# Four-deep raw kernel ring sharing its last slot with the output weights, and a spaced schedule for splitting the moving fields

A Trainium2 kernel in raw Bass, reviewed for correctness before it was run.

## The reference

~~~python
import numpy as np
import jax
import jax.numpy as jnp
def _softmax(x, axis=-1):
    return jax.nn.softmax(x, axis=axis)
def _gelu(x):
    return jax.nn.gelu(x, approximate=True)
def _silu(x):
    return jax.nn.silu(x)
def _sigmoid(x):
    return jax.nn.sigmoid(x)
def _layernorm(x, axis=-1, eps=1e-05):
    m = jnp.mean(x, axis=axis, keepdims=True)
    v = jnp.var(x, axis=axis, keepdims=True)
    return (x - m) / jnp.sqrt(v + eps)
def _scatter_add(tgt, idx, src, axis=0):
    return tgt.at[idx].add(src)
def _segment_sum(src, seg, n):
    return jax.ops.segment_sum(src, seg, n)
kernel_name = 'mk_rec_standalone_d1_rec_r8_bad525'
def setup_inputs(seed: int=0):
    np.random.seed(seed)
    _w = jnp.asarray
    def _rec_inputs():
        import jax
        import jax.numpy as jnp
        _rk = jax.random.key(seed)
        r_feat_emb = -0.000292821 + 1.00034 * jax.random.normal(jax.random.fold_in(_rk, 1), (2048, 32, 64), jnp.float32)
        return r_feat_emb
    r_feat_emb = _rec_inputs()
    def _L0_rec_setup():
        import jax, jax.numpy as jnp
        import numpy as np
        EMB_DIM = 64
        NUM_FIELDS = 32
        NUM_PAIRS = NUM_FIELDS * (NUM_FIELDS - 1) // 2
        D1 = 256
        BATCH = 256
        key = jax.random.key(seed)
        k1, k2, k3 = jax.random.split(key, 3)
        feat_emb = jax.random.normal(k1, (BATCH, NUM_FIELDS, EMB_DIM), dtype=jnp.float32)
        lim_k = float(np.sqrt(6.0 / (EMB_DIM + EMB_DIM)))
        kernel = jax.random.uniform(k2, (EMB_DIM, NUM_PAIRS, EMB_DIM), minval=-lim_k, maxval=lim_k, dtype=jnp.float32)
        lim_w = float(np.sqrt(6.0 / (NUM_PAIRS + D1)))
        W = jax.random.uniform(k3, (D1, NUM_PAIRS), minval=-lim_w, maxval=lim_w, dtype=jnp.float32)
        b = jnp.zeros((D1,), dtype=jnp.float32)
        return {'feat_emb': feat_emb, 'kernel': kernel, 'W': W, 'b': b}
    _L0_rec_all = _L0_rec_setup()
    _L0_rec_in = {k: v for k, v in _L0_rec_all.items() if k in ('kernel', 'W', 'b')}
    del _L0_rec_all
    return {'r_feat_emb': r_feat_emb, 'L0_rec_kernel': _L0_rec_in['kernel'], 'L0_rec_W': _L0_rec_in['W'], 'L0_rec_b': _L0_rec_in['b']}
def reference(r_feat_emb, L0_rec_kernel, L0_rec_W, L0_rec_b):
    import jax
    import jax.numpy as jnp
    def _L0_rec_ref(feat_emb, kernel, W, b):
        import jax, jax.numpy as jnp
        import numpy as np
        EMB_DIM = 64
        NUM_FIELDS = 32
        NUM_PAIRS = NUM_FIELDS * (NUM_FIELDS - 1) // 2
        D1 = 256
        BATCH = 256
        num_fields = feat_emb.shape[1]
        rows, cols = np.triu_indices(num_fields, k=1)
        p = feat_emb[:, rows, :]
        q = feat_emb[:, cols, :]
        pij = jnp.einsum('bpe,dpe,bpd->bp', p, kernel, q)
        return pij @ W.T + b
    y = _L0_rec_ref(r_feat_emb, L0_rec_kernel, L0_rec_W, L0_rec_b)
    return y
_drawn_inputs = setup_inputs
def setup_inputs(seed=0):
    import zlib
    import numpy as np
    out = dict(_drawn_inputs(seed))
    spreads = {'L0_rec_b': (0.0, 0.728)}
    factors = {}
    for name, (base, spread) in spreads.items():
        noise = np.random.default_rng([zlib.crc32(name.encode()), seed]).standard_normal(out[name].shape)
        drawn = base * np.exp(spread * noise) if base else spread * noise
        out[name] = jnp.asarray(drawn.astype(out[name].dtype))
    for name, factor in factors.items():
        out[name] = (out[name] * factor).astype(out[name].dtype)
    return out
~~~

## The kernel before

This version passed the check below.

~~~python
from contextlib import ExitStack
import concourse.bass as bass
import numpy as np
from concourse import mybir
F32 = mybir.dt.float32
F32R = mybir.dt.float32r
ALU = mybir.AluOpType
ACT = mybir.ActivationFunctionType
BATCH, FIELDS, EMB, OUT = 2048, 32, 64, 256
PAIRS = FIELDS * (FIELDS - 1) // 2
COLS = 512
TILES = BATCH // COLS
QUADS = FIELDS // 4
MOVING_SLOTS = 12
TERM_RING = 3
PRODUCT_RING = 16
PAIR_RING = 4
GROUP = 4
WEIGHT_RING = 4
RAW_RING = 3
SUM_GROUP = 4
SUM_LAG = 3
UNFOLDED = (14, 28)
PER_BANK = 32
def plan_units():
    units = []
    def quads(v):
        for u in range(v):
            units.extend([("quad", u, 4 * v + t) for t in range(4)])
    quads(4)
    quads(3)
    units += [("ab", 4, None), ("ab", 3, None), ("cc", 4, 3), ("ab", 5, None)]
    quads(5)
    quads(2)
    units += [("ab", 2, None), ("cc", 5, 2), ("ab", 6, None), ("ab", 0, None)]
    quads(6)
    quads(1)
    units += [("ab", 1, None), ("cc", 6, 1), ("ab", 7, None), ("cc", 0, 7)]
    quads(7)
    return units
UNITS = plan_units()
N = len(UNITS)
GROUPS = N // GROUP
SUM_GROUPS = N // SUM_GROUP
BANKS = -(-N // PER_BANK)
MOVING_FIELDS = [(16, 8, 4), (17, 9, 5), (18, 10, 6), (19, 11, 7), (12, 24, 28), (13, 25), (14, 26),
                 (15, 27), (20, 2), (21, 1, 29), (22, 30), (23, 3, 31)]
PAIR_QUADS = [4, 3, 5, 2, 6, 0, 1, 7]
TERM_SLOT = [n % TERM_RING for n in range(N - 1)] + [(N - 3) % TERM_RING]
PRODUCT_SLOT = [n % PRODUCT_RING for n in range(N)]
WEIGHT_SLOT = [g % WEIGHT_RING for g in range(GROUPS)]
def free_after(slots, n):
    before = [m for m in range(len(slots)) if slots[m] == slots[n] and m < n]
    return before[-1] + 1 if before else max(m for m in range(len(slots)) if slots[m] == slots[n]) + 1 - len(slots)
def sums_after(n):
    if n % SUM_GROUP < SUM_GROUP - 1:
        return []
    g = n // SUM_GROUP
    if g < SUM_LAG:
        return {0: [SUM_GROUPS - 2], 1: [SUM_GROUPS - 1], 2: []}[g] if EARLY else [g - SUM_LAG + SUM_GROUPS]
    return [g - SUM_LAG, g - SUM_LAG + 1] if EARLY and g == SUM_GROUPS - 1 else [g - SUM_LAG]
EARLY = SUM_GROUPS * SUM_GROUP % PRODUCT_RING != 0
def chunk_fields(unit, c):
    kind, v, w = unit
    if kind == "quad":
        return (w,)
    if kind == "ab":
        return ((4 * v + 3,), (4 * v + 1, 4 * v + 3))[c]
    return (4 * (v, w)[c] + 2,)
def fields_of(unit):
    return chunk_fields(unit, 0) + chunk_fields(unit, 1)
FIRST_USE = {j: min(n for n in range(N) if j in fields_of(UNITS[n])) for j in range(1, FIELDS)}
LAST_USE = {j: max(n for n in range(N) if j in fields_of(UNITS[n])) for j in range(1, FIELDS)}
QUAD_USES = [[n for n in range(N) if UNITS[n][:2] == ("quad", u)] for u in range(QUADS - 1)]
PAIR_USES = [[n for n in range(N) if UNITS[n][0] != "quad" and v in UNITS[n][1:]] for v in PAIR_QUADS]
def pair_index(i, j):
    return i * (FIELDS - 1) - i * (i - 1) // 2 + j - i - 1
def unit_pairs(unit):
    kind, v, w = unit
    if kind == "quad":
        return [(4 * v + t, w) for t in range(4)]
    if kind == "ab":
        return [(4 * v, 4 * v + 3), (4 * v + 1, 4 * v + 3), (4 * v + 2, 4 * v + 3), (4 * v, 4 * v + 1)]
    return [(4 * q + t, 4 * q + 2) for q in (v, w) for t in range(2)]
def chunk_columns(unit, c):
    pairs = [pair_index(i, j) for i, j in unit_pairs(unit)]
    if unit[0] == "quad":
        return [(pair, 32 * c + e) for pair in pairs for e in range(32)]
    return [(pair, e) for pair in pairs[2 * c:2 * c + 2] for e in range(EMB)]
SEL_WIDTH = 60
def selectors():
    sel = np.zeros((128, 3, SEL_WIDTH), np.float32)
    for t in range(4):
        sel[32 * t:32 * t + 32, 0, 28 + t] = 1
    for t in range(2):
        sel[64 * t:64 * t + 64, 1, 28 + t] = 1
        sel[64 * t:64 * t + 64, 2, 30 + t] = 1
    return sel
def row_of(n):
    return n // PER_BANK, n % 4, 4 * (n % PER_BANK // 4)
def pair_slots():
    slots = np.full((BANKS, 128), -1)
    for n, unit in enumerate(UNITS):
        k, q, r = row_of(n)
        slots[k, 32 * q + r:32 * q + r + 4] = [pair_index(i, j) for i, j in unit_pairs(unit)]
    return slots
LOADS = sorted(range(FIELDS // 2), key=lambda p: min(FIRST_USE[j] for j in (2 * p, 2 * p + 1) if j))
MADE = [j for p in LOADS for j in (2 * p, 2 * p + 1) if j]
RANK = {j: n for n, j in enumerate(MADE)}
def fields_in(p):
    return [j for j in (2 * p, 2 * p + 1) if j]
def moving_slot(j):
    return next(s for s, fields in enumerate(MOVING_FIELDS) if j in fields)
def slot_free(j):
    fields = MOVING_FIELDS[moving_slot(j)]
    at = fields.index(j)
    return LAST_USE[fields[at - 1]] + 1 - (0 if at else N)
CUT = N - 16
LEAD = 12
NEEDED = {j: min(FIRST_USE[i] for i in fields_in(j // 2)) for j in MADE}
DUE = {j: max(max(slot_free(i), NEEDED[i] - LEAD) for i in MADE[:RANK[j] + 1]) for j in MADE}
def in_window(due):
    return (due, 0) if due < CUT else (due - N, 1)
QUAD_GROUPS = [g for g in range(SUM_GROUPS) if UNITS[SUM_GROUP * g][0] == "quad"]
FOLDED = [g for g in QUAD_GROUPS if g not in UNFOLDED]
FOLDED_FIRST = [g for g in FOLDED if g >= 25 or g % 2]
def split_by_vector(g):
    return g < 3 or g % 4 == 0
def bass_pair_interactions(nc, x, x_quads, x_pairs, k, wt, bias, sel, out):
    with ExitStack() as ctx:
        def sb(name, shape, dt=F32):
            return ctx.enter_context(nc.sbuf_tensor(name, shape, dt))
        def sem(name):
            return ctx.enter_context(nc.semaphore(name))
        weights = sb("weights", [128, WEIGHT_RING, GROUP * 256], F32R)
        raw_k = sb("raw_k", [128, RAW_RING, GROUP * 256])
        raw_x = sb("raw_x", [128, 2, 2, COLS])
        moving = sb("moving", [128, MOVING_SLOTS, 2, COLS], F32R)
        quad_x = sb("quad_x", [128, QUADS - 1, 2, COLS])
        pair_x = sb("pair_x", [128, PAIR_RING, 2, COLS])
        products = sb("products", [128, PRODUCT_RING, 2, COLS])
        pair_sums = sb("pair_sums", [128, BANKS, COLS])
        wt_sb = sb("wt_sb", [128, BANKS, OUT])
        bias_sb = sb("bias_sb", [128, 2])
        sel_sb = sb("sel_sb", [128, 3, SEL_WIDTH])
        y_sb = sb("y_sb", [128, COLS])
        split_k = nc.dram_tensor("split_k", [GROUPS, 128, GROUP * 256], F32).ap()
        terms = [ctx.enter_context(nc.psum_tensor(f"terms{i}", [128, 2, COLS], F32)) for i in range(TERM_RING)]
        sums = ctx.enter_context(nc.psum_tensor("sums", [128, COLS], F32))
        y_ps = ctx.enter_context(nc.psum_tensor("y_ps", [128, COLS], F32))
        consts_landed = sem("consts_landed")
        raw_k_landed = [sem(f"raw_k_landed{i}") for i in range(RAW_RING)]
        raw_x_landed = [sem(f"raw_x_landed{i}") for i in range(2)]
        weights_landed = [sem(f"weights_landed{i}") for i in range(WEIGHT_RING)]
        split_stored = [sem(f"split_stored{i}") for i in range(WEIGHT_RING)]
        quad_x_landed = [sem(f"quad_x_landed{i}") for i in range(QUADS - 1)]
        pair_x_landed = [sem(f"pair_x_landed{i}") for i in range(PAIR_RING)]
        weights_rounded = sem("weights_rounded")
        weights_split = sem("weights_split")
        weights_split_dve = sem("weights_split_dve")
        highs_ready = sem("highs_ready")
        lows_ready = sem("lows_ready")
        terms_ready = sem("terms_ready")
        products_ready = sem("products_ready")
        folds_ready = sem("folds_ready")
        groups_summed = sem("groups_summed")
        sums_ready = sem("sums_ready")
        sums_saved = sem("sums_saved")
        y_ready = sem("y_ready")
        y_saved = sem("y_saved")
        y_stored = sem("y_stored")
        def wait(eng, s, tile, per_tile, more):
            if isinstance(tile, int):
                if per_tile * tile + more > 0:
                    eng.wait_ge(s, per_tile * tile + more)
            else:
                eng.wait_ge(s, tile * per_tile + more)
        def wait_split(eng, g):
            mine = sum(split_by_vector(f) == split_by_vector(g) for f in range(g + 1))
            eng.wait_ge(weights_split_dve if split_by_vector(g) else weights_split, mine)
        def wait_folded(eng, tile, g):
            if isinstance(tile, int) and tile == 0:
                eng.wait_ge(folds_ready, FOLDED_FIRST.index(g) + 1)
            else:
                wait(eng, folds_ready, tile, len(FOLDED), len(FOLDED_FIRST) - len(FOLDED) + FOLDED.index(g) + 1)
        def each_tile(eng, one_tile):
            one_tile(0, True)
            with eng.Fori(1, TILES) as tile:
                one_tile(tile, False)
        block = ctx.enter_context(nc.Block())
        @block.sync
        def _(sp):
            def one_tile(tile, first):
                todo = []
                for g in range(GROUPS):
                    raw_due = {0: -N, 1: -9, 2: -8, 3: -7}.get(g, GROUP * (g - 5) + 2)
                    todo.append((raw_due if first else GROUP * free_after(WEIGHT_SLOT, g), 2, "k", g))
                for n, p in enumerate(LOADS):
                    if first and n < 2:
                        due = (-N + 1, -10)[n]
                    else:
                        due = max(DUE[max(1, 2 * p)] - 4, DUE[fields_in(LOADS[n - 2])[-1]] - (0 if n > 1 else N))
                    todo.append((due, 4, "x", n))
                for u in range(QUADS - 1):
                    todo.append((QUAD_USES[u][0] - 16 + 2 * u if first else QUAD_USES[u][-1] + 1 - N, 1, "quad", u))
                for a in range(QUADS):
                    todo.append((PAIR_USES[a][0] - 16, 1, "pair", a))
                for _, _, kind, a in sorted(todo):
                    if kind == "k" and first:
                        if a >= RAW_RING:
                            wait_split(sp, a - RAW_RING)
                        for h in range(2):
                            sp.dma_start(raw_k[64 * h:64 * h + 64, a % RAW_RING, :], k[a]).then_inc(raw_k_landed[a % RAW_RING], 16)
                    elif kind == "k":
                        sp.wait_ge(split_stored[a % WEIGHT_RING], 16 * WEIGHT_SLOT.count(a % WEIGHT_RING))
                        wait(sp, terms_ready, tile, N, GROUP * free_after(WEIGHT_SLOT, a))
                        sp.dma_start(weights[:, a % WEIGHT_RING, :].bitcast(F32), split_k[a]).then_inc(weights_landed[a % WEIGHT_RING], 16)
                    elif kind == "x":
                        at = (tile * FIELDS + 2 * LOADS[a]) * EMB * COLS
                        source = x[at:at + 2 * EMB * COLS] if first else x[bass.ds(sp.snap(at), 2 * EMB * COLS)]
                        last = fields_in(LOADS[a - 2])[-1]
                        wait(sp, lows_ready, tile, len(MADE), RANK[last] + 1 - (0 if a > 1 else len(MADE)))
                        for h in range(2):
                            sp.dma_start(raw_x[64 * h:64 * h + 64, a % 2], source.rearrange("(f e b) -> e f b", f=2, b=COLS)
                                         ).then_inc(raw_x_landed[a % 2], 16)
                    elif kind == "quad":
                        wait(sp, products_ready, tile, N, QUAD_USES[a][-1] + 1 - N)
                        sp.dma_start(quad_x[:, a], x_quads[tile, a]).then_inc(quad_x_landed[a], 16)
                    else:
                        at = (tile * QUADS + PAIR_QUADS[a]) * 256 * COLS
                        source = x_pairs[at:at + 256 * COLS] if first else x_pairs[bass.ds(sp.snap(at), 256 * COLS)]
                        wait(sp, products_ready, tile, N, PAIR_USES[a - PAIR_RING][-1] + 1 - (0 if a >= PAIR_RING else N))
                        sp.dma_start(pair_x[:, a % PAIR_RING], source.rearrange("(p m b) -> p m b", m=2, b=COLS)
                                     ).then_inc(pair_x_landed[a % PAIR_RING], 16)
            each_tile(sp, one_tile)
        @block.tensor
        def _(pe):
            def sum_group(tile, g):
                if isinstance(tile, int) and tile == 0 and g == 0:
                    pe.wait_ge(consts_landed, 48)
                group = range(SUM_GROUP * g, SUM_GROUP * (g + 1))
                if SUM_GROUP * g % PER_BANK == 0:
                    wait(pe, sums_saved, tile, BANKS, SUM_GROUP * g // PER_BANK)
                if g in (FOLDED_FIRST if isinstance(tile, int) and tile == 0 else FOLDED):
                    wait_folded(pe, tile, g)
                    chunks = [0]
                else:
                    wait(pe, products_ready, tile, N, SUM_GROUP * (g + 1))
                    chunks = [0, 1]
                for c in chunks:
                    for n in group:
                        _, q, r = row_of(n)
                        s = 0 if UNITS[n][0] == "quad" else 1 + c
                        last = pe.matmul(sums[32 * q:32 * q + 32, :], sel_sb[:, s, 28 - r:60 - r],
                                         products[:, PRODUCT_SLOT[n], c, :], start=c == 0 and n % PER_BANK < 4,
                                         stop=False, tile_position=(0, 32 * q), skip_group_check=True)
                last.then_inc(groups_summed, 1)
            def y_part(tile, h, k):
                if h == 0 and k == 0:
                    wait(pe, sums_saved, tile, BANKS, BANKS)
                if k == 0:
                    wait(pe, y_saved, tile, 2, h)
                mm = pe.matmul(y_ps[:, :], wt_sb[:, k, 128 * h:128 * h + 128], pair_sums[:, k, :],
                               start=k == 0, stop=k == BANKS - 1)
                if k == BANKS - 1:
                    mm.then_inc(y_ready, 1)
            def one_tile(tile, first):
                for n, unit in enumerate(UNITS):
                    if n % GROUP == 0:
                        g = n // GROUP
                        if first:
                            wait_split(pe, g)
                        else:
                            per = WEIGHT_SLOT.count(g % WEIGHT_RING)
                            wait(pe, weights_landed[g % WEIGHT_RING], tile, 16 * per, 16 * (g // WEIGHT_RING + 1 - per))
                    new = [j for j in FIRST_USE if FIRST_USE[j] == n]
                    if new:
                        wait(pe, lows_ready, tile, len(MADE), max(RANK[j] for j in new) + 1)
                    wait(pe, products_ready, tile, N, free_after(TERM_SLOT, n))
                    for c in range(2):
                        at = 256 * (n % GROUP) + 128 * c
                        for j, rows in zip(chunk_fields(unit, c), (128, 64)):
                            for part in range(2):
                                mm = pe.matmul(terms[TERM_SLOT[n]][0:rows, c, :], weights[:, n // GROUP % WEIGHT_RING, at:at + rows],
                                               moving[:, moving_slot(j), part, :], start=part == 0, stop=part == 1)
                    mm.then_inc(terms_ready, 1)
                    for g in sums_after(n):
                        if g <= n // SUM_GROUP:
                            sum_group(tile, g)
                        elif not first:
                            sum_group(tile - 1, g)
                    if not first and n in Y_AT:
                        y_part(tile - 1, *Y_AT[n])
            each_tile(pe, one_tile)
            for g in range(SUM_GROUPS - 2, SUM_GROUPS):
                sum_group(TILES - 1, g)
            for h in range(2):
                for k in range(BANKS):
                    y_part(TILES - 1, h, k)
        @block.vector
        def _(dve):
            def low_k(g):
                dve.wait_ge(weights_rounded, g + 1)
                w = weights[64:128, g % WEIGHT_RING, :]
                nc.vector.tensor_tensor(w, raw_k[64:128, g % RAW_RING, :], w.bitcast(F32), ALU.subtract).then_inc(weights_split_dve, 1)
            def one_tile(tile, first):
                for n, (kind, u, w) in enumerate(UNITS):
                    for g in range(GROUPS):
                        if first and split_by_vector(g) and n == max(0, g, GROUP * (g - 3) + 2):
                            low_k(g)
                    if kind == "quad" and n == QUAD_USES[u][0]:
                        wait(dve, quad_x_landed[u], tile, 16, 16)
                    for a, v in enumerate(PAIR_QUADS):
                        if PAIR_USES[a][0] == n:
                            per = QUADS // PAIR_RING
                            wait(dve, pair_x_landed[a % PAIR_RING], tile, 16 * per, 16 * (a // PAIR_RING + 1))
                    wait(dve, groups_summed, tile, SUM_GROUPS, -(-free_after(PRODUCT_SLOT, n) // SUM_GROUP))
                    wait(dve, terms_ready, tile, N, n + 1)
                    if kind == "quad":
                        xi = quad_x[:, u]
                    elif kind == "ab":
                        xi = pair_x[:, PAIR_QUADS.index(u) % PAIR_RING]
                    else:
                        lo, hi = sorted(PAIR_QUADS.index(v) % PAIR_RING for v in (u, w))
                        xi = pair_x[:, lo:hi + 1:hi - lo, 0, :]
                    nc.vector.tensor_tensor(products[:, PRODUCT_SLOT[n]], terms[TERM_SLOT[n]][:, :, :], xi,
                                            ALU.mult).then_inc(products_ready, 1)
            each_tile(dve, one_tile)
        @block.gpsimd
        def _(pool):
            def low(tile, j):
                wait(pool, highs_ready, tile, len(MADE), RANK[j] + 1)
                at = moving_slot(j)
                nc.gpsimd.tensor_tensor(moving[:, at, 1, :], raw_x[:, LOADS.index(j // 2) % 2, j % 2, :],
                                        moving[:, at, 0, :].bitcast(F32), ALU.subtract).then_inc(lows_ready, 1)
            def low_k(g, lows, folds):
                wait(pool, lows_ready, 0, 0, lows)
                wait(pool, folds_ready, 0, 0, folds)
                pool.wait_ge(weights_rounded, g + 1)
                w = weights[64:128, g % WEIGHT_RING, :]
                nc.gpsimd.tensor_tensor(w, raw_k[64:128, g % RAW_RING, :], w.bitcast(F32), ALU.subtract).then_inc(weights_split, 1)
                wait_split(pool, g)
            def fold(tile, g):
                wait(pool, products_ready, tile, N, SUM_GROUP * (g + 1))
                at = PRODUCT_SLOT[SUM_GROUP * g]
                z = products[:, at:at + SUM_GROUP]
                nc.gpsimd.tensor_tensor(z[:, :, 0, :], z[:, :, 0, :], z[:, :, 1, :], ALU.add).then_inc(folds_ready, 1)
            def one_tile(tile, first):
                todo = [(*in_window(DUE[j]), "low", RANK[j]) for j in MADE]
                todo += [(*in_window(SUM_GROUP * (g + 1) + 1), "fold", g) for g in (FOLDED_FIRST if first else FOLDED)]
                if first:
                    todo += [(GROUP * (g - 3) + 1, 0, "low_k", g) for g in range(GROUPS) if not split_by_vector(g)]
                lows = folds = 0
                for _, back, kind, a in sorted(todo):
                    if kind == "low_k":
                        low_k(a, lows, folds)
                    elif kind == "low":
                        low(tile, MADE[a])
                        lows += 1
                    elif not (first and back):
                        fold(tile - back, a)
                        folds += 1
            each_tile(pool, one_tile)
            for g in FOLDED:
                if in_window(SUM_GROUP * (g + 1) + 1)[1]:
                    fold(TILES - 1, g)
        @block.scalar
        def _(act):
            def high(tile, j):
                at = LOADS.index(j // 2)
                per = len(LOADS) // 2
                wait(act, raw_x_landed[at % 2], tile, 32 * per, 32 * (at // 2 + 1))
                wait(act, terms_ready, tile, N, slot_free(j))
                nc.scalar.copy(moving[:, moving_slot(j), 0, :], raw_x[:, at % 2, j % 2, :]).then_inc(highs_ready, 1)
            def round_k(g):
                act.wait_ge(raw_k_landed[g % RAW_RING], 32 * (g // RAW_RING + 1))
                if g >= WEIGHT_RING:
                    act.wait_ge(terms_ready, GROUP * (g - WEIGHT_RING + 1))
                    act.wait_ge(split_stored[g % WEIGHT_RING], 16 * (g // WEIGHT_RING))
                nc.scalar.copy(weights[:, g % WEIGHT_RING, :], raw_k[:, g % RAW_RING, :]).then_inc(weights_rounded, 1)
            def save_sums(tile, k):
                wait(act, groups_summed, tile, SUM_GROUPS, min((k + 1) * PER_BANK // SUM_GROUP, SUM_GROUPS))
                wait(act, y_ready, tile, 2, 0)
                nc.scalar.copy(pair_sums[:, k, :], sums[:, :]).then_inc(sums_saved, 1)
            def save_y(tile, h):
                wait(act, y_ready, tile, 2, h + 1)
                wait(act, y_stored, tile, 32, 16 * h)
                nc.scalar.activation(y_sb[:], y_ps[:, :], ACT.Identity, bias=bias_sb[:, h:h + 1]).then_inc(y_saved, 1)
                wait(act, y_saved, tile, 2, h + 1)
                act.dma_start(out[h, tile], y_sb[:]).then_inc(y_stored, 16)
            def one_tile(tile, first):
                todo = [(*in_window(DUE[j] - 1), "high", RANK[j]) for j in MADE]
                todo += [(*in_window(min(PER_BANK * (k + 1) + SUM_GROUP * SUM_LAG - 1, N + SUM_GROUP * 2)), "sums", k) for k in range(BANKS)]
                todo += [(max(n for n in Y_AT if Y_AT[n][0] == h) + 1, 1, "y", h) for h in range(2)]
                if first:
                    todo += [(GROUP * (g - 3), 0, "round_k", g) for g in range(GROUPS)]
                    todo += [(GROUP * (g - 3) + (4 if split_by_vector(g) else 6), 0, "store_k", g) for g in range(GROUPS)]
                    todo += [(0, 0, "consts", a) for a in range(3)]
                for _, back, kind, a in sorted(todo):
                    if kind == "high":
                        high(tile, MADE[a])
                    elif kind == "round_k":
                        round_k(a)
                    elif kind == "store_k":
                        wait_split(act, a)
                        act.dma_start(split_k[a], weights[:, a % WEIGHT_RING, :].bitcast(F32)).then_inc(split_stored[a % WEIGHT_RING], 16)
                    elif kind == "consts":
                        chip, dram = ((sel_sb, sel), (wt_sb, wt), (bias_sb, bias))[a]
                        act.dma_start(chip[:], dram).then_inc(consts_landed, 16)
                    elif not (first and back):
                        (save_sums if kind == "sums" else save_y)(tile - back, a)
            each_tile(act, one_tile)
            save_sums(TILES - 1, BANKS - 1)
            for h in range(2):
                save_y(TILES - 1, h)
            act.wait_ge(y_stored, 32 * TILES)
Y_AT = {14: (0, 0), 16: (0, 1), 18: (0, 2), 20: (0, 3), 25: (1, 0), 27: (1, 1), 29: (1, 2), 31: (1, 3)}
def kernel(r_feat_emb, L0_rec_kernel, L0_rec_W, L0_rec_b):
    import concourse.bacc as bacc
    from concourse.bass_utils import run_bass_kernel_spmd
    x = np.ascontiguousarray(np.asarray(r_feat_emb).reshape(TILES, COLS, FIELDS, EMB).transpose(0, 2, 3, 1))
    x_quads = x.reshape(TILES, QUADS, 4, 2, 32, COLS)[:, :QUADS - 1].transpose(0, 1, 2, 4, 3, 5)
    x_quads = np.ascontiguousarray(x_quads.reshape(TILES, QUADS - 1, 128, 2, COLS))
    x_pairs = x.reshape(TILES, QUADS, 4, EMB, COLS)[:, :, [0, 2, 1, 0]].reshape(TILES, QUADS, 2, 2, EMB, COLS)
    x_pairs = np.ascontiguousarray(x_pairs.transpose(0, 1, 2, 4, 3, 5)).reshape(-1)
    cols = [col for unit in UNITS for c in range(2) for col in chunk_columns(unit, c)]
    k = np.asarray(L0_rec_kernel).reshape(EMB, PAIRS * EMB)[:, [pair * EMB + e for pair, e in cols]]
    k = np.ascontiguousarray(k.reshape(EMB, GROUPS, -1).transpose(1, 0, 2))
    slots = pair_slots().T
    w = np.asarray(L0_rec_W)
    wt = np.zeros((128, BANKS, OUT), w.dtype)
    wt[slots >= 0] = w.T[slots[slots >= 0]]
    bias = np.ascontiguousarray(np.asarray(L0_rec_b).reshape(2, 128).T)
    arrays = {"x": x.reshape(-1), "x_quads": x_quads, "x_pairs": x_pairs, "k": k, "wt": wt, "bias": bias, "sel": selectors()}
    nc = bacc.Bacc("TRN2", target_bir_lowering=False, num_devices=1)
    args = [nc.dram_tensor(f"in_{n}", a.shape, mybir.dt.from_np(a.dtype), kind="ExternalInput").ap()
            for n, a in arrays.items()]
    out = nc.dram_tensor("out_y", [2, TILES, 128, COLS], F32, kind="ExternalOutput").ap()
    bass_pair_interactions(nc, *args, out)
    r = run_bass_kernel_spmd(nc, [{f"in_{n}": a for n, a in arrays.items()}], core_ids=[0])
    y = np.asarray(r.results[0]["out_y"])
    return np.ascontiguousarray(y.transpose(1, 3, 0, 2).reshape(BATCH, OUT))
~~~

## The change

The change deepens the ring that stages raw kernel groups from three slots to four, so that loads in the first batch tile run further ahead of the rounding and splitting. The SBUF for it comes from placing the output weight matrix in the ring's last slot, loaded by the sync queue once the first tile has finished with that slot, under its own semaphore. The due times of the field high/low splits are rebuilt backwards from first use with a spacing of two units, then clamped to slot availability and the tile window, so that the splits do not arrive in bursts.

~~~diff
--- before.py
+++ after.py
@@ -16,9 +16,9 @@
 PRODUCT_RING = 16
 PAIR_RING = 4
 GROUP = 4
 WEIGHT_RING = 4
-RAW_RING = 3
+RAW_RING = 4
 SUM_GROUP = 4
 SUM_LAG = 3
 UNFOLDED = (14, 28)
 PER_BANK = 32
@@ -116,10 +116,15 @@
     at = fields.index(j)
     return LAST_USE[fields[at - 1]] + 1 - (0 if at else N)
 CUT = N - 16
 LEAD = 12
-NEEDED = {j: min(FIRST_USE[i] for i in fields_in(j // 2)) for j in MADE}
-DUE = {j: max(max(slot_free(i), NEEDED[i] - LEAD) for i in MADE[:RANK[j] + 1]) for j in MADE}
+SPACING = 2
+DUE = {}
+for j in reversed(MADE):
+    needed = min(FIRST_USE[i] for i in fields_in(j // 2)) - LEAD
+    DUE[j] = min([needed] + [DUE[i] - SPACING for i in MADE[RANK[j] + 1:RANK[j] + 2]])
+for j in MADE:
+    DUE[j] = max([slot_free(j), DUE[j], -N + CUT] + [DUE[i] for i in MADE[:RANK[j]]])
 def in_window(due):
     return (due, 0) if due < CUT else (due - N, 1)
 QUAD_GROUPS = [g for g in range(SUM_GROUPS) if UNITS[SUM_GROUP * g][0] == "quad"]
 FOLDED = [g for g in QUAD_GROUPS if g not in UNFOLDED]
@@ -139,17 +144,18 @@
         quad_x = sb("quad_x", [128, QUADS - 1, 2, COLS])
         pair_x = sb("pair_x", [128, PAIR_RING, 2, COLS])
         products = sb("products", [128, PRODUCT_RING, 2, COLS])
         pair_sums = sb("pair_sums", [128, BANKS, COLS])
-        wt_sb = sb("wt_sb", [128, BANKS, OUT])
+        wt_sb = raw_k[:, RAW_RING - 1, :].rearrange("p (k o) -> p k o", k=BANKS)
         bias_sb = sb("bias_sb", [128, 2])
         sel_sb = sb("sel_sb", [128, 3, SEL_WIDTH])
         y_sb = sb("y_sb", [128, COLS])
         split_k = nc.dram_tensor("split_k", [GROUPS, 128, GROUP * 256], F32).ap()
         terms = [ctx.enter_context(nc.psum_tensor(f"terms{i}", [128, 2, COLS], F32)) for i in range(TERM_RING)]
         sums = ctx.enter_context(nc.psum_tensor("sums", [128, COLS], F32))
         y_ps = ctx.enter_context(nc.psum_tensor("y_ps", [128, COLS], F32))
         consts_landed = sem("consts_landed")
+        w_landed = sem("w_landed")
         raw_k_landed = [sem(f"raw_k_landed{i}") for i in range(RAW_RING)]
         raw_x_landed = [sem(f"raw_x_landed{i}") for i in range(2)]
         weights_landed = [sem(f"weights_landed{i}") for i in range(WEIGHT_RING)]
         split_stored = [sem(f"split_stored{i}") for i in range(WEIGHT_RING)]
@@ -231,14 +237,20 @@
                         source = x_pairs[at:at + 256 * COLS] if first else x_pairs[bass.ds(sp.snap(at), 256 * COLS)]
                         wait(sp, products_ready, tile, N, PAIR_USES[a - PAIR_RING][-1] + 1 - (0 if a >= PAIR_RING else N))
                         sp.dma_start(pair_x[:, a % PAIR_RING], source.rearrange("(p m b) -> p m b", m=2, b=COLS)
                                      ).then_inc(pair_x_landed[a % PAIR_RING], 16)
-            each_tile(sp, one_tile)
+            def load_w():
+                wait_split(sp, max(g for g in range(GROUPS) if g % RAW_RING == RAW_RING - 1))
+                sp.dma_start(wt_sb, wt).then_inc(w_landed, 16)
+            one_tile(0, True)
+            load_w()
+            with sp.Fori(1, TILES) as tile:
+                one_tile(tile, False)
         @block.tensor
         def _(pe):
             def sum_group(tile, g):
                 if isinstance(tile, int) and tile == 0 and g == 0:
-                    pe.wait_ge(consts_landed, 48)
+                    pe.wait_ge(consts_landed, 32)
                 group = range(SUM_GROUP * g, SUM_GROUP * (g + 1))
                 if SUM_GROUP * g % PER_BANK == 0:
                     wait(pe, sums_saved, tile, BANKS, SUM_GROUP * g // PER_BANK)
                 if g in (FOLDED_FIRST if isinstance(tile, int) and tile == 0 else FOLDED):
@@ -257,8 +269,9 @@
                 last.then_inc(groups_summed, 1)
             def y_part(tile, h, k):
                 if h == 0 and k == 0:
                     wait(pe, sums_saved, tile, BANKS, BANKS)
+                    pe.wait_ge(w_landed, 16)
                 if k == 0:
                     wait(pe, y_saved, tile, 2, h)
                 mm = pe.matmul(y_ps[:, :], wt_sb[:, k, 128 * h:128 * h + 128], pair_sums[:, k, :],
                                start=k == 0, stop=k == BANKS - 1)
@@ -394,9 +407,9 @@
                 todo += [(max(n for n in Y_AT if Y_AT[n][0] == h) + 1, 1, "y", h) for h in range(2)]
                 if first:
                     todo += [(GROUP * (g - 3), 0, "round_k", g) for g in range(GROUPS)]
                     todo += [(GROUP * (g - 3) + (4 if split_by_vector(g) else 6), 0, "store_k", g) for g in range(GROUPS)]
-                    todo += [(0, 0, "consts", a) for a in range(3)]
+                    todo += [(0, 0, "consts", a) for a in range(2)]
                 for _, back, kind, a in sorted(todo):
                     if kind == "high":
                         high(tile, MADE[a])
                     elif kind == "round_k":
@@ -404,9 +417,9 @@
                     elif kind == "store_k":
                         wait_split(act, a)
                         act.dma_start(split_k[a], weights[:, a % WEIGHT_RING, :].bitcast(F32)).then_inc(split_stored[a % WEIGHT_RING], 16)
                     elif kind == "consts":
-                        chip, dram = ((sel_sb, sel), (wt_sb, wt), (bias_sb, bias))[a]
+                        chip, dram = ((sel_sb, sel), (bias_sb, bias))[a]
                         act.dma_start(chip[:], dram).then_inc(consts_landed, 16)
                     elif not (first and back):
                         (save_sums if kind == "sums" else save_y)(tile - back, a)
             each_tile(act, one_tile)
~~~

## The check

The check is the build for the chip, then a run in the instruction-level simulator with its race detector on. The run must end, and the outputs must be finite and agree with the reference within bounds. The ways it can end:

A. it passes
B. a data race: two accesses to the same memory (SBUF, PSUM or DRAM) that nothing orders, a PSUM bank conflict among them
C. a semaphore race: a wait that different increments can meet, or an increment or clear that is not ordered with a wait and can change what the wait sees
D. deadlock or hang: instructions wait on each other for ever, whether the build finds the cycle, the simulator stops, or the run times out
E. NaN or inf turns up in an output or on the way
F. wrong values: finite, but they differ from the reference by more than the check allows
G. a read of memory that was never written or still holds another tile's data, or an access out of bounds
H. the build refuses the kernel: no space, an operand or instruction that the hardware rules do not allow, or a check of the builder such as low-precision accumulation
I. the chip stops the program with an error

## The review, before the run

**The shared slot (least trusted place).** `wt_sb` is now `raw_k[:, RAW_RING - 1, :]`.
- There are 31 groups, so slot 3 holds groups 3, 7, …, 27, and `load_w` waits on the split of group 27.
- None of these is a vector group (`g < 3 or g % 4 == 0`), so the wait is on `weights_split >= 19`. That counts the Pool groups up to 27, in Pool's program order.
- Pool's `low_k(27)` waits `weights_rounded >= 28`, so ScalarE's read of the slot is finished too. ScalarE had already waited for both halves of that load on `raw_k_landed[3]`.
- All earlier readers and writers of the slot are therefore ordered before the weight DMA.
- Later tiles load `split_k` straight into `weights`, so nothing overwrites the slot again.
- PE waits `w_landed >= 16` before the first `y_part`. One DMA makes that increment and the count is never reset.

**Constants.** Two DMAs give `consts_landed` 32, and PE waits for 32. `bias_sb` has no direct wait on ScalarE. It is still covered through PE's wait and `groups_summed`, as before.

**Raw ring.** Load g waits for the split of g-4. `raw_k_landed[g % 4]` expects `32 * (g // 4 + 1)`, matching two DMAs per load. Load g+4 cannot be issued before g was consumed, so increments do not mix.

**New due times, in MADE order.** -16, -14, -12, -10 (16–19); 0, 2, 4, 6 (12–15); 13, 15, 17, 19 (20–23); 31 to 37 (8–11); 39 to 45 (24–27); 50, 50, 52 (1–3); 68 to 74 (4–7); 85 four times (28–31).
- They are monotone, so `highs_ready` and `lows_ready` still count in RANK order.
- All lie below CUT = 108, so no low or high falls into the "back" window that those branches ignore.
- Each is at least `slot_free(j)` and earlier than the field's first use. The closest are field 29, 85 against 94, and field 31, also 85 against 94.
- `high` still waits `terms_ready` for the slot's previous field, so with the splits in MADE order `moving` is safe whatever the due times.

**raw_x loads.** Keys in later tiles are -20, -16, -4, 0, 9, 13, 27, 31, 35, 39, 46, 46, 64, 68, 81, 81. Each is at or after the low it waits for; the tightest is load 11, at 46 against field 27 at 45. Each also comes at least three before its own `high`.

**Deadlock across the tile boundary.** Pool now runs low 16 of the next tile (-16) before fold 26 of this one (-15), and PE needs fold 26 at unit 119.
- Low 16 needs `high` 16, hence load 0, which sits behind `quad` 1 and products up to 103.
- ScalarE must first finish `save_sums` 2, which needs group 23, summed at unit 107.
- Neither needs fold 26, so there is no cycle.
- Low 12 (0) now precedes fold 30 (1). It needs products up to 119 and terms up to 120, while fold 30 is needed only at unit 7 of the next tile.
- In tile 0, ScalarE's `store_k` 30 needs Pool's `low_k` 30 (109), which comes before the next tile's low 16.
- `load_w` needs `low_k` 27 (97), which depends on nothing later on the sync queue.

**First tile start.** `high` 18 now precedes `round_k` 0. Load 1 has no wait, so ScalarE proceeds. `store_k` 0–2 wait on vector splits at units 0–2, whose lows come first.

**Space and build.** `raw_k` grows by 4 KiB per partition and the 4 KiB `wt_sb` goes, so the total is unchanged. The rearranged view is [128, 4, 256] F32 with partitions in dim 0, fully written by the DMA before use.

**Numerics, PSUM.** The arithmetic is the same. The guards on `sums`, `y_ps` and `terms` are untouched.

Chances: A 93%, B 2%, C 1%, D 2%, E 0.3%, F 0.5%, G 0.4%, H 0.6%, I 0.2%.

Forecast: A

## The result

The version passed the check.

## Which parts matter

Each of these was run through the same check:

- the change without its part at lines 235 to 240 (from `each_tile(sp, one_tile)`) of the kernel before: deadlocked ("DeadlockException: Deadlock detected! / simulate(): machine quiescent with 6 timeline(s) still parked — deadlock: /   core 0 I-111: parked on SemWait { wait: SyncWait { sync_type: semaphore, id: 129, ant_name: Some("weights_split_dve"), wait_mode: sem_ge_imm, wait_value: Some(5), wait_reg: None }, receive_overhead_ns: 0 }")
- the change without its part at lines 261 to 261 (from `if k == 0:`) of the kernel before: passed the check

## Why

The version passed as printed. The riskiest places hold for these reasons.

**The shared slot.** `wt_sb` is a view of `raw_k[:, RAW_RING - 1, :]`, so the weight load must come after every use of slot 3 as a raw group. With 31 groups, slot 3 holds groups 3, 7, …, 27. `load_w` waits for the split of the largest one, 27. No group in slot 3 satisfies `g < 3 or g % 4 == 0`, so the Pool splits them all, and the wait is `weights_split >= 19`. The Pool's `low_k` for group 27 first waits `weights_rounded >= 28`, so ScalarE's read of the slot is over as well. Naming group 23 instead would leave group 27's read unordered with the weight DMA. Waiting only on `weights_rounded` would leave the Pool's read of partitions 64 to 127 unordered. Neither slip was run.

**No later writer.** From the second tile on, kernel groups come from `split_k` straight into `weights`, so `raw_k` is not written again.

**The constants count.** The weight load left the `consts` list, so two DMAs bring `consts_landed` to 32, and the wait went from 48 to 32. The part starting at line 235 holds this new count as well as `load_w`. Leaving it out deadlocked, and the printed wait places the stop in the first tile:
- In code order PE issues unit 15, then enters `sum_group` for group 0 and waits for 48, which never comes.
- DVE reaches unit 16, whose product slot needs `groups_summed >= 1`, and stops there. Its `low_k` for group 8 stands later, at unit 22.
- The vector groups up to 8 are 0, 1, 2, 4, 8, so `weights_split_dve` stays at 4. The sync queue, about to load group 12, waits for group 8's split, which is the printed value 5.

The report names one of six parked timelines, so the other stops are read from the code. Read with the code, this run therefore shows the count to be needed. It does not test the absence of `load_w` alone. By the code that would also hang, at the first `y_part`, because nothing else raises `w_landed`; this was not run.

**The wait on `w_landed`.** The part at line 261 is `pe.wait_ge(w_landed, 16)`, and the kernel passed without it. No other semaphore in the code is raised by the weight load. What PE does have is waits on `weights_landed` for loads queued on the same engine after `load_w`, before the first `y_part` at unit 14 of the second tile. Whether the detector counted that as order is not settled.

**The spaced schedule.** Due times only order the programs; the guards remain. `high` still waits `terms_ready` for `slot_free(j)`, and PE still waits `lows_ready` by rank. The forward pass keeps due times monotone in MADE order, which the rank counts need. The clamp at `-N + CUT` keeps them at -16 or later. All stay below CUT = 108, so none falls into the "back" window that the `high` and `low` branches ignore. Lows of the next tile now stand before folds 26 and 30 on the Pool, and what they wait for lies earlier than those folds. No run isolates this part or the deeper ring.

**Space.** `raw_k` grew by 4 KiB per partition and the separate 4 KiB `wt_sb` went.

## On a chip

The pass without `pe.wait_ge(w_landed, 16)` does not show that the wait can go on a chip: by the Trainium skill's page "DMA: Bandwidth & Descriptors", completion is not FIFO per issuing engine, and the full count on a DMA's own semaphore is what shows its data landed. Whether the deeper ring and the spacing save time on the chip rests on nothing shown.

## The review in hindsight

The forecast was right. The deciding step was listing slot 3's groups up to 27, turning the wait into `weights_split >= 19`, and adding that later tiles never write `raw_k`. The line "Two DMAs give `consts_landed` 32, and PE waits for 32" is the one a run bears out: with the old count back and `load_w` gone, the kernel deadlocked in the first tile.

The review also leaned on "PE waits `w_landed >= 16` before the first `y_part`". That is a true statement of the code's order, but the run without that wait passed, so this check did not need it. The cross-tile walk through fold 26 and fold 30 was worth doing, because the new schedule moves lows ahead of those folds; no run isolates it. No real flaw shows.

## What to carry to other kernels

When a buffer moves into the last slot of a ring, find the largest index that lands in that slot, check that the wait covers every engine that reads it, and check that nothing writes the ring afterwards. When a load leaves a group that shares one semaphore, recount the increments against the wait: the variant with the stale count hung, and the tool printed a different semaphore from the one with the wrong count. A pass with a DMA wait removed does not make the wait spare; the completion semaphore is what shows that the data has landed.
